# A change to a kernel

A Trainium2 kernel in raw Bass. Each change is traced through the code before it is run; then its result is given, and at the end why.

## The inputs

From the reference program:

~~~python
kernel_name = 'mk_conv_seq_d1_conv_nhwc768_r4_406329'
_drawn_inputs = setup_inputs
def setup_inputs(seed: int=0):
    np.random.seed(seed)
    _w = jnp.asarray
    def _rec_inputs():
        import jax
        import jax.numpy as jnp
        _gk = jax.random.key(seed)
        x = -0.0002221 + 1 * jax.random.normal(jax.random.fold_in(_gk, 1), (8, 16, 16, 192), jnp.float32)
        return x
    x = _rec_inputs()
    def _L0_conv_setup():
        import jax, jax.numpy as jnp
        import numpy as np
        B, H, W, C = (8, 16, 16, 192)
        HEADS = 12
        KD = C // HEADS
        WS = 14
        MLP_DIM = 768
        EPS = 1e-06
        def layer_norm(x, g, b):
            mu = jnp.mean(x, axis=-1, keepdims=True)
            var = jnp.var(x, axis=-1, keepdims=True)
            return (x - mu) * jax.lax.rsqrt(var + EPS) * g + b
        key = jax.random.key(seed)
        ks = jax.random.split(key, 10)
        s = 0.02
        return {'x': jax.random.normal(ks[0], (B, H, W, C), jnp.float32), 'ln1_g': jnp.ones((C,), jnp.float32), 'ln1_b': jnp.zeros((C,), jnp.float32), 'qkv_w': jax.random.normal(ks[1], (C, 3 * C), jnp.float32) * s, 'qkv_b': jnp.zeros((3 * C,), jnp.float32), 'proj_w': jax.random.normal(ks[2], (C, C), jnp.float32) * s, 'proj_b': jnp.zeros((C,), jnp.float32), 'rel_h': jax.random.normal(ks[3], (2 * WS - 1, KD), jnp.float32) * s, 'rel_w': jax.random.normal(ks[4], (2 * WS - 1, KD), jnp.float32) * s, 'ln2_g': jnp.ones((C,), jnp.float32), 'ln2_b': jnp.zeros((C,), jnp.float32), 'mlp_w1': jax.random.normal(ks[5], (C, MLP_DIM), jnp.float32) * s, 'mlp_b1': jnp.zeros((MLP_DIM,), jnp.float32), 'mlp_w2': jax.random.normal(ks[6], (MLP_DIM, C), jnp.float32) * s, 'mlp_b2': jnp.zeros((C,), jnp.float32)}
    _L0_conv_all = _L0_conv_setup()
    _L0_conv_in = {k: v for k, v in _L0_conv_all.items() if k in ('ln1_g', 'ln1_b', 'qkv_w', 'qkv_b', 'proj_w', 'proj_b', 'rel_h', 'rel_w', 'ln2_g', 'ln2_b', 'mlp_w1', 'mlp_b1', 'mlp_w2', 'mlp_b2')}
    del _L0_conv_all
    return {'x': x, 'L0_conv_ln1_g': _L0_conv_in['ln1_g'], 'L0_conv_ln1_b': _L0_conv_in['ln1_b'], 'L0_conv_qkv_w': _L0_conv_in['qkv_w'], 'L0_conv_qkv_b': _L0_conv_in['qkv_b'], 'L0_conv_proj_w': _L0_conv_in['proj_w'], 'L0_conv_proj_b': _L0_conv_in['proj_b'], 'L0_conv_rel_h': _L0_conv_in['rel_h'], 'L0_conv_rel_w': _L0_conv_in['rel_w'], 'L0_conv_ln2_g': _L0_conv_in['ln2_g'], 'L0_conv_ln2_b': _L0_conv_in['ln2_b'], 'L0_conv_mlp_w1': _L0_conv_in['mlp_w1'], 'L0_conv_mlp_b1': _L0_conv_in['mlp_b1'], 'L0_conv_mlp_w2': _L0_conv_in['mlp_w2'], 'L0_conv_mlp_b2': _L0_conv_in['mlp_b2']}
def setup_inputs(seed=0):
    import zlib
    import numpy as np
    out = dict(_drawn_inputs(seed))
    spreads = {'L0_conv_ln1_g': (1.0, 0.6),
     'L0_conv_ln1_b': (0.0, 0.8),
     'L0_conv_qkv_b': (0.0, 0.283),
     'L0_conv_proj_b': (0.0, 0.1),
     'L0_conv_ln2_g': (1.0, 0.6),
     'L0_conv_ln2_b': (0.0, 0.8),
     'L0_conv_mlp_b1': (0.0, 0.279),
     'L0_conv_mlp_b2': (0.0, 0.1)}
    factors = {'L0_conv_qkv_w': 6.735, 'L0_conv_rel_h': 8.0, 'L0_conv_rel_w': 8.0}
    for name, (base, spread) in spreads.items():
        noise = np.random.default_rng([zlib.crc32(name.encode()), seed]).standard_normal(out[name].shape)
        drawn = base * np.exp(spread * noise) if base else spread * noise
        out[name] = jnp.asarray(drawn.astype(out[name].dtype))
    for name, factor in factors.items():
        out[name] = (out[name] * factor).astype(out[name].dtype)
    return out
~~~

## The kernel

This version passes the check below. Parts that the changes do not touch are left out, as marked.

~~~python
from contextlib import ExitStack
import concourse.bass as bass
from concourse import mybir
F32 = mybir.dt.float32
F32R = mybir.dt.float32r
ACT = mybir.ActivationFunctionType
ALU = mybir.AluOpType
AX = mybir.AxisListType
B, H, W, C = 8, 16, 16, 192
HEADS = 12
KD = C // HEADS
WS = 14
MLP = 768
EPS = 1e-6
NIMG = H * W
T = B * NIMG
P = 128
NT = T // P
CHUNK = 512
NCH = T // CHUNK
WIN = WS * WS
HALF = WIN // 2
SIDE = WS * (W - WS)
REST = NIMG - WIN
MAIN = B * WIN
PAIR = 2 * REST
NP = B // 2
PADS = T
KCOLS = T + WIN
R_BIAS = 3 * KD
R_MASK = R_BIAS + 4 * WS
R_MAX = R_MASK + 6
ROWS = R_MAX + 2
MASKED = -1.0e30
A8 = 8
VD = KD + 1
QUAD = 2 * WIN + PAIR
RING = 3
LEAD = 3
def natural(ap, img0, n):
    return ap[:, img0 * NIMG:(img0 + n) * NIMG].rearrange("p (i h w) -> p i h w", i=n, h=H)
def images_of(group):
    first = 4 * (group % 2) + group // 2
    return first, first + 2
def rest(ap):
    return ap[:, MAIN:T].rearrange("p (i t) -> p i t", i=B)
def window_attention_block(nc, x, qkv_w, proj_w, mlp_w1, mlp_w2, vectors, rows, rel, kconst, qconst, selector, ident_in, out):
    x_tiles = x.rearrange("b h w c -> (b h w) c").rearrange("(t p) c -> p t c", p=P)
    out_tiles = out.rearrange("b h w c -> (b h w) c").rearrange("(t p) c -> p t c", p=P)
    with ExitStack() as ctx:
        base = -(-nc.sbuf_base // 32) * 32
        def room(at, *tensors):
            placed = []
            for name, shape, *dt in tensors:
                placed.append(nc.alloc_sbuf_tensor_at(name, shape, dt[0] if dt else F32, offset=at))
                n = 4
                for k in shape[1:]:
                    n *= k
                at += -(-n // 32) * 32
            assert at <= nc.sbuf_usable_end, (at, nc.sbuf_usable_end)
            return at, placed
        def sem(name):
            return ctx.enter_context(nc.semaphore(name))
        ps = ctx.enter_context(nc.psum_tensor("ps", [P, 8, 512], F32))
# ... lines 65 to 73 left out
        split, (hl0, hl1, hl2, bias8, bias4) = room(
            end, ("hl0", [P, 2, T]), ("hl1", [P, 2, KCOLS]), ("hl2", [P, 2, KCOLS]), ("bias8", [P, 2, 2, T]),
            ("bias4", [P, 2, T]))
# ... lines 77 to 83 left out
            ("wp0", [P, C]), ("wp1", [C - P, C]), ("on0", [P, T]), ("rb", [P, 2, C]), ("sel_in", [2 * A8, 2, P]), ("sel", [2 * A8, 2, P], F32R))
        assert late <= split
        gl_at = end + 2 * 4 * NT * C + 3 * 8 * CHUNK + 32
        _, (xt, ht0, ht1, xf0, xf2, xf1, wq0, wq1, relc) = room(
            split, ("xt", [P, 2, 4, C]), ("ht0", [P, T]), ("ht1", [C - P, T]), ("xf0", [P, T]), ("xf2", [P, T]),
            ("xf1", [P, T]), ("wq0", [P, 3 * C]), ("wq1", [C - P, 3 * C]), ("relc", [P, 2, 2 * WS - 1]))
        den_parts = kst.rearrange("p (g l c) -> p g l c", g=4, l=2)
        _, (reld8, reld4, wpe0, wpe1, vb) = room(
            split, ("reld8", [P, 2, 2 * WS - 1, A8]), ("reld4", [P, 2, 2 * WS - 1, HEADS - A8]), ("wpe0", [P, C]),
            ("wpe1", [C - P, C]), ("vb", [P, 2, P]))
        assert 4 * 2 * 4 * C >= 4 * (2 * (2 * WS - 1) * HEADS + 2 * C + 2 * P)
        htw = (bias4[:, 0], bias4[:, 1])
        _, (qop2, kop2, pm, ppad, prest, osb, ot0, ot1) = room(
            split, ("qop2", [ROWS, T], F32R), ("kop2", [ROWS, KCOLS], F32R), ("pm", [HALF, 2, 2, 2 * WIN]),
            ("ppad", [HALF, 2, B * REST]), ("prest", [PAIR, B * REST]), ("osb", [P, 2, QUAD]),
            ("ot0", [P, T]), ("ot1", [C - P, T]))
        _, (on1,) = room(split, ("on1", [C - P, T]))
# ... lines 101 to 117 left out
        x_in = [s["x0_in"], s["x1_in"], s["x2_in"], s["x3_in"]]
        G1A, B1A, G1B, B1B, G2A, B2A, G2B, B2B = range(8)
        BQKV = 8
        BM1 = 11
        SCL = 17
        BV = 20
        def place(h):
            if h < A8:
                return (0, KD * h), (1, KD * h)
            return (2, KD * (h - A8)), (2, 64 + KD * (h - A8))
        def bias_views(v):
            kind, b = v // 4, v % 4
            r0, r1 = (0, 112) if kind < 2 else (0, 56) if kind == 2 else (64, 120)
            bank = ps[r0:r1, 4 + v % 4, :].rearrange("p (j i t) -> p j i t", j=4, i=B)
            n = min(4, WS - 4 * b)
            def places(part):
                main = bias[min(kind, 2)][r0:r1, part]
                r = rest(main)
                main = main[:, 0:MAIN].rearrange("p (i h w) -> p i h w", i=B, h=WS)
                side = r[:, :, 0:SIDE].rearrange("p i (h w) -> p i h w", h=WS)
                low = r[:, :, SIDE:REST].rearrange("p i (h w) -> p i h w", w=W)
                if kind % 2 == 0:
                    main, side, low = (a.rearrange("p i h w -> p h i w") for a in (main, side, low))
                    return main[:, 4 * b:4 * b + n], side[:, 4 * b:4 * b + n], low
                main, side, low = (a.rearrange("p i h w -> p w i h") for a in (main, side, low))
                return main[:, 4 * b:4 * b + n], low[:, 4 * b:4 * b + 4], side
            if kind % 2 == 0:
                src = (bank[:, 0:n, :, 0:WS], bank[:, 0:n, :, WS:W], bank[:, 2:4])
            else:
                src = (bank[:, 0:n, :, 0:WS], bank[:, :, :, WS:H], bank[:, 2:4, :, 0:WS])
            return list(zip(src, places(0), places(1)))[:3 if b == 3 else 2]
        def score_bank(n):
            return (n + (n > 1) + (n > 9)) % 2
        REST_MAX_BANK, MAIN_MAX_BANK = 0, 1
        def spread_bank(j):
            return (1 + j) % 2
        def rest_views(tile_, src):
            o, n = rest(tile_), natural(src, 0, B)
            return ((o[:, :, 0:SIDE].rearrange("p i (h w) -> p i h w", h=WS), n[:, :, 0:WS, WS:W]),
                    (o[:, :, SIDE:REST].rearrange("p i (h w) -> p i h w", w=W), n[:, :, WS:H, :]))
        def output_rows(h):
            dst, r0 = (ot0, KD * h) if h < A8 else (ot1, KD * (h - A8))
            return [(den[32 * (h % 4):32 * (h % 4) + 32, h // 4], osb[KD:P:32, h % 2])] + [
                (dst[r0:r0 + KD, QUAD * j:QUAD * (j + 1)], osb[32 * j:32 * j + KD, h % 2]) for j in range(4)]
        def operands_loaded(h):
            return 16 * sum(5 if n < A8 else 8 for n in range(h % RING, h + 1, RING))
        N_LATE, N_HIDDEN = 6 * 16, 5 * 16
        block = ctx.enter_context(nc.Block())
        @block.sync
        def _(sp):
            def load_x(c):
                sp.dma_start(xt[:, c % 2], x_tiles[:, 4 * c:4 * c + 4, :]).then_inc(x_in[c], 16)
            load_x(0)
            sp.dma_start(ident[:], ident_in).then_inc(s["vec_in"], 16)
            sp.dma_start(vec[:], vectors).then_inc(s["vec_in"], 16)
            load_x(1)
            for wt, r0, r1 in ((wq0, 0, P), (wq1, P, C)):
                for d0, s0, n in ((0, 0, P), (P, C, P), (2 * P, P, C - P), (2 * P + C - P, C + P, 2 * C - P)):
                    sp.dma_start(wt[:, d0:d0 + n], qkv_w[r0:r1, s0:s0 + n]).then_inc(s["w_in"], 16)
            sp.dma_start(kst[R_BIAS:ROWS, :], kconst).then_inc(s["kst_in"], 16)
            sp.dma_start(kst[0:ROWS - R_MASK, :], qconst).then_inc(s["kst_in"], 16)
            for j in range(A8):
                sp.dma_start(relc[KD * j:KD * (j + 1)], rel).then_inc(s["rel_in"], 16)
            def lay_constants(slot):
                k, q = kop[slot].bitcast(F32), qop[slot].bitcast(F32)
                for dst, n, c0, w in ((0, B, 0, WIN), (MAIN, NP, WIN, PAIR), (PADS, 1, WIN + PAIR, WIN)):
                    sp.dma_start(k[R_BIAS:ROWS, dst:dst + n * w].rearrange("p (i t) -> p i t", i=n),
                                 kst[R_BIAS:ROWS, c0:c0 + w].unsqueeze(1).to_broadcast([ROWS - R_BIAS, n, w])
                                 ).then_inc(const_in[slot], 16)
                for dst, c0, w in ((0, 0, 2 * WIN), (MAIN, 2 * WIN, PAIR)):
                    sp.dma_start(q[R_MASK:ROWS, dst:dst + NP * w].rearrange("p (i t) -> p i t", i=NP),
                                 kst[0:ROWS - R_MASK, c0:c0 + w].unsqueeze(1).to_broadcast([ROWS - R_MASK, NP, w])
                                 ).then_inc(const_in[slot], 16)
            def load_operands(h):
                (tq, rq), (tk, rk) = place(h)
                q, k, sl = qop[h % RING].bitcast(F32), kop[h % RING].bitcast(F32), op_in[h % RING]
                if h >= RING:
                    sp.wait_ge(s["st_done"], 6 * (h - RING + 1))
                if h == 0:
                    sp.wait_ge(s["lo_ready"], 18)
                    sp.wait_ge(s["hi_ready"], 12)
                    sp.wait_ge(s["rest_hi_ready"], 6)
                    sp.wait_ge(s["pads_ready"], 4)
                src = hl[tq][rq:rq + KD, :, 0:T]
                sp.dma_start(q[0:2 * KD], src).then_inc(sl, 16)
                sp.dma_start(q[2 * KD:R_BIAS], src[:, 0]).then_inc(sl, 16)
                src = hl[tk][rk:rk + KD]
                sp.dma_start(k[0:2 * KD], src[:, 0:1].to_broadcast([KD, 2, KCOLS])).then_inc(sl, 16)
                sp.dma_start(k[2 * KD:R_BIAS], src[:, 1]).then_inc(sl, 16)
                if h == 0:
                    sp.wait_ge(s["bhi_ready"], 8)
                    sp.wait_ge(s["blo_ready"], 8)
                if h == A8:
                    sp.wait_ge(s["bhi_ready"], 16)
                    sp.wait_ge(s["blo_ready"], 16)
                if h < A8:
                    sp.dma_start(q[R_BIAS:R_MASK], bias8[h:h + A8 * (WS - 1) + 1:A8]).then_inc(sl, 16)
                else:
                    n = HEADS - A8
                    for a_ in range(2):
                        r0 = 64 * a_ + h - A8
                        for l in range(2):
                            sp.dma_start(q[R_BIAS + 2 * a_ + l:R_MASK:4], bias4[r0:r0 + n * (WS - 1) + 1:n, l]).then_inc(sl, 16)
            sp.wait_ge(s["kst_in"], 32)
            lay_constants(0)
            for c in range(2, NCH):
                sp.wait_ge(s["tp_done"], 2 * (c - 1))
                load_x(c)
            lay_constants(1)
            sp.wait_ge(s["tp_done"], 2 * NCH)
            sp.dma_start(wpe0[:], proj_w[0:P]).then_inc(s["wpe_in"], 16)
            sp.dma_start(wpe1[:], proj_w[P:C]).then_inc(s["wpe_in"], 16)
            load_operands(0)
            load_operands(1)
            sp.wait_ge(s["vshift_ready"], 1)
            sp.wait_ge(s["bhi_ready"], 16)
            sp.wait_ge(s["blo_ready"], 16)
            lay_constants(2)
            def load_main_shifts(h):
                sp.wait_ge(s["shift_ready"], 2 * h + 1)
                sp.dma_start(qop[h % RING].bitcast(F32)[R_MAX:ROWS, 0:MAIN], shift[:, h % 2]).then_inc(shift_in[h % 2], 16)
            def load_rest_shifts(h):
                sp.wait_ge(s["shift_ready"], 2 * h + 2)
                sp.dma_start(qop[h % RING].bitcast(F32)[R_MAX:ROWS, MAIN:T], shift_rest[:, h % 2]).then_inc(rest_shift_in[h % 2], 16)
            load_main_shifts(0)
            for h in range(HEADS):
                if h + 2 < HEADS:
                    load_operands(h + 2)
                load_rest_shifts(h)
                if h + 1 < HEADS:
                    load_main_shifts(h + 1)
                if h == HEADS - 3:
# ... lines 250 to 275 left out
        def _(pool):
            g = nc.gpsimd
            n_chain = [0]
            def after(ins):
                n_chain[0] += 1
                ins.then_inc(s["chain_pool"], 1)
                pool.wait_ge(s["chain_pool"], n_chain[0])
            def normalise(c):
                pool.wait_ge(x_in[c], 16)
                pool.wait_ge(s["rstd_ready"], c + 1)
                for k in range(4):
                    t = 4 * c + k
                    g.tensor_scalar(xt[:, c % 2, k], xt[:, c % 2, k], rstd[:, t:t + 1], nmr[:, t:t + 1],
                                    ALU.mult, ALU.add).then_inc(s["xn_ready"], 1)
            def split_lo(m, c):
                pool.wait_ge(s["hi_ready"], 3 * c + m + 1)
                n = slice(2 * c * WIN, 2 * (c + 1) * WIN)
                g.tensor_tensor(lo[m][:, n].rearrange("p (i h w) -> p i h w", i=2, h=WS).bitcast(F32R),
                                natural(xf[m], 2 * c, 2)[:, :, 0:WS, 0:WS],
                                hi[m][:, n].rearrange("p (i h w) -> p i h w", i=2, h=WS),
                                ALU.subtract).then_inc(s["lo_ready"], 1)
            normalise(0)
            normalise(1)
            normalise(2)
            def relative_tables():
                pool.wait_ge(s["rel_in"], 16 * A8)
                pool.wait_ge(s["tp_done"], 2 * NCH)
                for d, nh in ((reld8, A8), (reld4, HEADS - A8)):
                    g.tensor_tensor(d[:].rearrange("p a r j -> p (a r) j"),
                                    relc[:].rearrange("p a r -> p (a r)").unsqueeze(2).to_broadcast([P, 2 * (2 * WS - 1), nh]),
                                    vec[:, 24:24 + nh].unsqueeze(1).to_broadcast([P, 2 * (2 * WS - 1), nh]),
                                    ALU.mult).then_inc(s["reld_ready"], 1)
            for c in range(NCH):
                if c == NCH - 1:
                    relative_tables()
                for m in range(3):
                    split_lo(m, c)
                if c == 0:
                    normalise(3)
            pool.wait_ge(s["bs_ready"], 1)
            def pads(m, n):
                b_ = bs[:, m:m + 1].to_broadcast([P, WIN])
                g.tensor_copy(hi[m][:, PADS:KCOLS].bitcast(F32R), b_).then_inc(s["pads_ready"], 1)
                pool.wait_ge(s["pads_ready"], 2 * n + 1)
                g.tensor_tensor(lo[m][:, PADS:KCOLS].bitcast(F32R), b_, hi[m][:, PADS:KCOLS],
                                ALU.subtract).then_inc(s["pads_ready"], 1)
            pads(1, 0)
            pads(2, 1)
            def store_heads_output(h):
                pool.wait_ge(s["osb_ready"], 2 * (h + 1))
                for dst, src in output_rows(h):
                    pool.dma_start(dst, src).then_inc(o_in[h % 2], 16)
            for h in range(HEADS - 2):
                store_heads_output(h)
# ... lines 330 to 355 left out
        def _(act):
            a = nc.scalar
            def std_of(c):
                act.wait_ge(s["var_ready"], c + 1)
                a.activation(std[:, 4 * c:4 * c + 4], var[:, 4 * c:4 * c + 4], ACT.Sqrt).then_inc(s["std_ready"], 1)
            def channels0(c):
                act.wait_ge(s["tp_done"], 2 * c + 1)
                a.activation(ht0[:, c * CHUNK:(c + 1) * CHUNK], ps[:, c % 2, :], ACT.Identity,
                             scale=vec[:, G1A:G1A + 1], bias=vec[:, B1A:B1A + 1]).then_inc(s["ht0_ready"], 1)
            def unit(m, c):
                u = 3 * c + m
                act.wait_ge(s["proj_done"], u + 1)
                a.activation(xf[m][:, c * CHUNK:(c + 1) * CHUNK], ps[:, 4 + u % 4, :], ACT.Identity,
                             scale=vec[:, SCL + m:SCL + m + 1], bias=bs[:, m:m + 1]).then_inc(s["xf_ready"], 1)
            act.wait_ge(s["vec_in"], 2 * 16)
            std_of(0)
            std_of(1)
            act.wait_ge(s["bs_ready"], 1)
            for c in range(NCH):
                channels0(c)
                if c + 2 < NCH:
                    std_of(c + 2)
                for m in range(3):
                    unit(m, c)
                    if c == NCH - 1:
                        act.wait_ge(s["xf_ready"], 3 * c + m + 1)
                        for o, i in rest_views(hi[m], xf[m]):
                            a.copy(o.bitcast(F32R), i).then_inc(s["rest_hi_ready"], 1)
            def bias_hi(v):
                act.wait_ge(s["bias_done"], v + 1)
                for src, high, _ in bias_views(v):
                    o = a.copy(high.bitcast(F32R), src)
                o.then_inc(s["bhi_ready"], 1)
            for v in range(8):
                bias_hi(v)
            for u in range(10):
                act.wait_ge(s["v_done"], u + 1)
                n = HALF if u < 8 else PAIR
                src = ps[0:n, u % 4, 0:2 * C].rearrange("p (k h d) -> p k h d", k=2, h=HEADS)
                dst = v_main[:, 2 * u:2 * u + 2] if u < 8 else v_rest[:, 2 * (u - 8):2 * (u - 8) + 2]
                for k in range(2):
                    o = a.copy(dst[:, k, :, 0:KD], src[:, k])
                o.then_inc(s["v_ready"], 1)
            act.wait_ge(s["vshift_done"], 1)
            a.copy(vshift[:], ps[:, 2, 0:C]).then_inc(s["vshift_ready"], 1)
            for v in range(8, 16):
                bias_hi(v)
            def main_shifts(h):
                act.wait_ge(s["mt_done"], 2 * h + 1)
                if h >= 2:
                    act.wait_ge(shift_in[h % 2], 16 * (h // 2))
                a.copy(shift[:, h % 2].bitcast(F32R), ps[0:4 * B, MAIN_MAX_BANK, 0:HALF]).then_inc(s["shift_ready"], 1)
            def rest_shifts(h):
                act.wait_ge(s["mt_done"], 2 * h + 2)
                if h >= 2:
                    act.wait_ge(rest_shift_in[h % 2], 16 * (h // 2))
                a.copy(shift_rest[:, h % 2].bitcast(F32R), ps[0:2 * NP, REST_MAX_BANK, 0:PAIR]).then_inc(s["shift_ready"], 1)
# ... lines 413 to 429 left out
            def main_output(h):
                if h >= 2:
                    act.wait_ge(o_in[h % 2], 5 * 16 * (h // 2))
                act.wait_ge(s["pv_done"], 6 * h + 4)
                a.copy(osb[:, h % 2, 0:2 * WIN], ps[:, 6, 0:2 * WIN]).then_inc(s["osb_ready"], 1)
            def rest_output(h):
                act.wait_ge(s["pv_done"], 6 * h + 6)
                a.copy(osb[:, h % 2, 2 * WIN:QUAD], ps[:, 7, 0:PAIR]).then_inc(s["osb_ready"], 1)
            main_shifts(0)
            rest_shifts(0)
            for h in range(HEADS):
                for gi in range(6):
                    exp_group(h, gi)
# ... lines 443 to 453 left out
            def second_std(k):
                n = slice(NT // 2 * k, NT // 2 * (k + 1))
                act.wait_ge(s["st2_var"], k + 1)
                a.activation(std[:, n], var[:, n], ACT.Sqrt).then_inc(s["st2_std"], 1)
# ... lines 458 to 478 left out
        def _(dve):
            v_ = nc.vector
            n_chain = [0]
            def after(ins):
                n_chain[0] += 1
                ins.then_inc(s["chain_dve"], 1)
                dve.wait_ge(s["chain_dve"], n_chain[0])
            def stats_of(src, tiles):
                for t in tiles:
                    o = v_.bn_stats(stats[:, t], src(t))
                after(o)
                for t in tiles:
                    o = v_.bn_aggr(mv[:, t], stats[:, t])
                after(o)
            def rstd_of(t0, t1):
                after(v_.reciprocal(rstd[:, t0:t1], std[:, t0:t1]))
                return v_.scalar_tensor_tensor(nmr[:, t0:t1], mv[:, t0:t1, 0], -1.0, rstd[:, t0:t1], ALU.mult, ALU.mult)
# ... lines 496 to 501 left out
            v_.tensor_tensor(bs[:], vec[:, BQKV:BQKV + 3], vec[:, SCL:SCL + 3], ALU.mult).then_inc(s["bs_ready"], 1)
            def early_stats(c):
                dve.wait_ge(x_in[c], 16)
                stats_of(lambda t: xt[:, c % 2, t - 4 * c], range(4 * c, 4 * c + 4))
                v_.tensor_scalar(var[:, 4 * c:4 * c + 4], mv[:, 4 * c:4 * c + 4, 1], EPS, None,
                                 ALU.add).then_inc(s["var_ready"], 1)
            def early_rstd(c):
                dve.wait_ge(s["std_ready"], c + 1)
                rstd_of(4 * c, 4 * c + 4).then_inc(s["rstd_ready"], 1)
            def channels1(c):
                dve.wait_ge(s["tp_done"], 2 * c + 2)
                v_.tensor_scalar(ht1[:, c * CHUNK:(c + 1) * CHUNK], ps[0:64, 2 + c % 2, :], vec[0:64, G1B:G1B + 1],
                                 vec[0:64, B1B:B1B + 1], ALU.mult, ALU.add).then_inc(s["ht1_ready"], 1)
            def split_hi(m, c):
                dve.wait_ge(s["xf_ready"], 3 * c + m + 1)
                v_.tensor_copy(hi[m][:, 2 * c * WIN:2 * (c + 1) * WIN].rearrange("p (i h w) -> p i h w", i=2, h=WS).bitcast(F32R),
                               natural(xf[m], 2 * c, 2)[:, :, 0:WS, 0:WS]).then_inc(s["hi_ready"], 1)
            def window_order(c):
                dve.wait_ge(s["ht0_ready"], c + 1)
                dve.wait_ge(s["ht1_ready"], c + 1)
                for kc, (ht, r) in enumerate(((ht0, P), (ht1, C - P))):
                    v_.tensor_copy(htw[kc][0:r, 2 * c * WIN:2 * (c + 1) * WIN].rearrange("p (i h w) -> p i h w", i=2, h=WS),
                                   natural(ht, 2 * c, 2)[:, :, 0:WS, 0:WS]).then_inc(s["htw_ready"], 1)
                if c == NCH - 1:
                    for kc, (ht, r) in enumerate(((ht0, P), (ht1, C - P))):
                        for o, i in rest_views(htw[kc][0:r], ht):
                            v_.tensor_copy(o, i).then_inc(s["htw_ready"], 1)
            early_stats(0)
            early_stats(1)
            early_rstd(0)
            for c in range(NCH):
                if c + 1 < NCH:
                    early_rstd(c + 1)
                channels1(c)
                if c + 2 < NCH:
                    early_stats(c + 2)
                window_order(c)
                if c:
                    for m in range(3):
# ... lines 541 to 547 left out
            v_.tensor_copy(vb[:, 0], vec[:, BV:BV + 1].to_broadcast([P, P]))
            v_.tensor_copy(vb[:, 1], vec[:, BV + 1:BV + 2].to_broadcast([P, P])).then_inc(s["vb_ready"], 1)
            def bias_lo(v):
                dve.wait_ge(s["bhi_ready"], v + 1)
                if v == 8:
                    dve.wait_ge(s["v_done"], 10)
                for src, high, low in bias_views(v):
                    o = v_.tensor_tensor(low.bitcast(F32R), src, high, ALU.subtract)
                o.then_inc(s["blo_ready"], 1)
            for v in range(12):
                bias_lo(v)
            def maxima(h, n):
                k, bank = 12 * h + n, score_bank(n)
                dve.wait_ge(s["s_done"], k + 1)
                if n == 0 and h >= 2:
                    dve.wait_ge(s["mt_done"], 2 * (h - 1))
                if n < B:
                    v_.tensor_reduce(nmax[0:HALF, h % 2, 2 * n:2 * n + 2],
                                     ps[0:HALF, bank, 0:2 * WIN].rearrange("p (t k) -> p t k", t=2),
                                     AX.X, ALU.max, negate=True).then_inc(s["max_ready"], 1)
                else:
                    p_ = 2 * B + n - B
                    v_.tensor_reduce(nmax[:, h % 2, p_:p_ + 1], ps[0:PAIR, bank, 0:PAIR + WIN],
                                     AX.X, ALU.max, negate=True).then_inc(s["max_ready"], 1)
            def maxima_parts(high, low, m, n_done):
                dve.wait_ge(s["max_ready"], n_done)
                after(v_.tensor_copy(high.bitcast(F32R), m))
                v_.tensor_tensor(low.bitcast(F32R), m, high, ALU.subtract).then_inc(s["parts_ready"], 1)
            def reciprocal_parts(k):
                after(v_.reciprocal(den[:, k], den[:, k]))
                high, low = den_parts[:, k, 0], den_parts[:, k, 1]
                after(v_.tensor_copy(high.bitcast(F32R), den[:, k]))
                v_.tensor_tensor(low.bitcast(F32R), den[:, k], high, ALU.subtract).then_inc(s["rden_ready"], 1)
            for h in range(HEADS):
                for n in range(B):
                    maxima(h, n)
                    if h == 0 and n % 2:
                        bias_lo(12 + n // 2)
                p_ = parts[:, h % 2]
                maxima_parts(p_[:, 0:2 * B], p_[:, 2 * B:4 * B], nmax[0:HALF, h % 2, 0:2 * B], 12 * h + B)
                for n in range(B, 12):
                    maxima(h, n)
                p_ = parts_rest[:, h % 2]
                maxima_parts(p_[:, 0:NP], p_[:, NP:2 * NP], nmax[:, h % 2, 2 * B:2 * B + NP], 12 * (h + 1))
                if h == HEADS - 2:
                    dve.wait_ge(o_in[0], 5 * 16 * A8 // 2)
                    dve.wait_ge(o_in[1], 5 * 16 * A8 // 2)
                    for k in range(2):
                        reciprocal_parts(k)
            def tokens_of(ap, j):
                n = natural(ap, 2 * j, 2)
                return n[:, :, 0:WS, 0:WS], n[:, :, 0:WS, WS:W], n[:, :, WS:H, :]
            def in_quadrant(ap):
                r = ap[:, 2 * WIN:QUAD].rearrange("p (i t) -> p i t", i=2)
                return (ap[:, 0:2 * WIN].rearrange("p (i h w) -> p i h w", i=2, h=WS),
                        r[:, :, 0:SIDE].rearrange("p i (h w) -> p i h w", h=WS),
                        r[:, :, SIDE:REST].rearrange("p i (h w) -> p i h w", w=W))
            def normalise(k, j):
                dst, src, n = ((on0, ot0, P), (on1, ot1, C - P))[k]
                dve.wait_ge(s["bc_done"], 4 * k + j + 1)
                for d, x1, x2 in zip(tokens_of(dst[0:n], j), in_quadrant(src[0:n, QUAD * j:QUAD * (j + 1)]),
                                     in_quadrant(ps[0:n, spread_bank(j), :])):
                    o = v_.tensor_tensor(d, x1, x2, ALU.mult)
                o.then_inc(s["on_ready"], 1)
            def residual_of_eight(u):
                dve.wait_ge(s["pr8_done"], u + 1)
                dve.wait_ge(s["xpb_ready"], u // 2 + 1)
                v_.tensor_tensor(xres[:, 2 * u:2 * u + 2], ps[:, u % 2, 0:2 * C].rearrange("p (k c) -> p k c", k=2),
                                 xres[:, 2 * u:2 * u + 2], ALU.add).then_inc(s["res_ready"], 1)
# ... lines 617 to 646 left out
            def second_rstd(k):
                dve.wait_ge(s["st2_std"], k + 1)
                rstd_of(NT // 2 * k, NT // 2 * (k + 1)).then_inc(s["st2_rstd"], 1)
# ... lines 650 to 663 left out
            def results(c):
                for u in (2 * c, 2 * c + 1):
                    dve.wait_ge(s["m2_done"], u + 1)
                    dve.wait_ge(s["xb2_ready"], c + 1)
                    v_.tensor_tensor(xn2[:, 2 * u:2 * u + 2], ps[:, 4 + u % 2, 0:2 * C].rearrange("p (k c) -> p k c", k=2),
                                     xres[:, 2 * u:2 * u + 2], ALU.add).then_inc(s["y_ready"], 1)
# ... lines 670 to 680 left out
        def _(pe):
            mm = nc.tensor.matmul
            pe.wait_ge(s["vec_in"], 2 * 16)
            def transposes(c, src, ready, done, banks, evac, n):
                pe.wait_ge(ready, 4 * (c + 1))
                if c >= 2:
                    for e in evac:
                        pe.wait_ge(e, n * (c - 1))
                for k in range(4):
                    o = nc.tensor.transpose(ps[:, banks[0] + c % 2, P * k:P * (k + 1)], src(c, k)[:, 0:P], ident[:])
                o.then_inc(done, 1)
                for k in range(4):
                    o = nc.tensor.transpose(ps[0:64, banks[1] + c % 2, P * k:P * (k + 1)], src(c, k)[:, P:C], ident[:])
                o.then_inc(done, 1)
# ... lines 695 to 704 left out
                        o = mm(ps[:, 4 + u % 4, :], wt[:, P * m:P * (m + 1)], ht[:, cols], start=(k == 0), stop=(k == 1))
                    o.then_inc(s["proj_done"], 1)
            def early_src(c, k):
                return xt[:, c % 2, k]
            for c in range(NCH):
                transposes(c, early_src, s["xn_ready"], s["tp_done"], (0, 2), (s["ht0_ready"], s["ht1_ready"]), 1)
                if c:
                    project(c - 1)
            project(NCH - 1)
            def relative_bias(v):
                kind, b = v // 4, v % 4
                if v == 0:
                    pe.wait_ge(s["reld_ready"], 2)
                    pe.wait_ge(s["xf_ready"], 12)
                if v >= 4:
                    pe.wait_ge(s["blo_ready"], v - 3)
                table, nh = (reld8, A8) if kind < 2 else (reld4, HEADS - A8)
                table = table[:, kind % 2].rearrange("p r j -> p (r j)")
                part = slice(0, 112) if kind < 2 else slice(0, 56) if kind == 2 else slice(64, 120)
                src = natural(xf0 if kind < 2 else xf2, 0, B)
                for j in range(4):
                    idx = 4 * b + j
                    shift0 = WS - 1 - idx % WS
                    r = src[:, :, idx, :] if kind in (0, 2) else src[:, :, :, idx]
                    o = mm(ps[part, 4 + v % 4, P * j:P * (j + 1)], table[:, shift0 * nh:(shift0 + WS) * nh], r,
                           start=True, stop=True)
                o.then_inc(s["bias_done"], 1)
            for v in range(8):
                relative_bias(v)
            for u in range(10):
                if u < 4:
                    pe.wait_ge(s["ht0_ready"], NCH)
                    pe.wait_ge(s["ht1_ready"], NCH)
                if u == 0:
                    pe.wait_ge(s["htw_ready"], 2 * NCH + 4)
                if u >= 4:
                    pe.wait_ge(s["v_ready"], u - 3)
                for k in range(2):
                    n, c0 = (HALF, HALF * (2 * u + k)) if u < 8 else (PAIR, MAIN + PAIR * (2 * (u - 8) + k))
                    for kc, (wt, r) in enumerate(((wq0, P), (wq1, C - P))):
                        o = mm(ps[0:n, u % 4, C * k:C * (k + 1)], htw[kc][0:r, c0:c0 + n], wt[:, 2 * C:3 * C],
                               start=(kc == 0), stop=(kc == 1))
                o.then_inc(s["v_done"], 1)
            pe.wait_ge(s["wpe_in"], 32)
            pe.wait_ge(s["vb_ready"], 1)
            pe.wait_ge(s["v_ready"], 7)
            mm(ps[:, 2, 0:C], vb[:, 0], wpe0[:], start=True, stop=False)
            mm(ps[:, 2, 0:C], vb[0:C - P, 1], wpe1[:], start=False, stop=True).then_inc(s["vshift_done"], 1)
            for v in range(8, 12):
                relative_bias(v)
            def score_piece(h, n):
                k, bank = 12 * h + n, score_bank(n)
                q, kk = qop[h % RING], kop[h % RING]
                if n == 0:
                    pe.wait_ge(op_in[h % RING], operands_loaded(h))
                    pe.wait_ge(const_in[h % RING], 5 * 16)
                    if h == 0:
                        pe.wait_ge(s["v_ready"], 10)
                if n in (2, 10):
                    pe.wait_ge(s["max_ready"], k)
                elif n == 11:
                    pe.wait_ge(s["shift_ready"], 2 * h + 1)
                elif h and n == 3:
                    pe.wait_ge(s["shift_ready"], 2 * h)
                elif k >= 2:
                    pe.wait_ge(s["max_ready"], k - 1)
                if n < B:
                    for t in range(2):
                        o = mm(ps[0:HALF, bank, WIN * t:WIN * (t + 1)],
                               q[0:R_MASK, WIN * n + HALF * t:WIN * n + HALF * (t + 1)],
                               kk[0:R_MASK, WIN * n:WIN * (n + 1)], start=True, stop=True)
                else:
                    c0 = MAIN + PAIR * (n - B)
                    mm(ps[0:PAIR, bank, 0:PAIR], q[0:R_MAX, c0:c0 + PAIR], kk[0:R_MAX, c0:c0 + PAIR], start=True, stop=True)
                    o = mm(ps[0:PAIR, bank, PAIR:PAIR + WIN], q[0:R_MAX, c0:c0 + PAIR], kk[0:R_MAX, PADS:KCOLS],
                           start=True, stop=True)
                o.then_inc(s["s_done"], 1)
            def main_max_rows(h):
                pe.wait_ge(s["max_ready"], 12 * h + 9)
                pe.wait_ge(s["parts_ready"], 2 * h + 1)
                nc.tensor.transpose(ps[0:4 * B, MAIN_MAX_BANK, 0:HALF], parts[:, h % 2, :],
                                    ident[0:HALF, 0:HALF]).then_inc(s["mt_done"], 1)
            def rest_max_rows(h):
                pe.wait_ge(s["parts_ready"], 2 * h + 2)
                if h + 1 < HEADS:
                    pe.wait_ge(s["max_ready"], 12 * (h + 1) + 1)
                nc.tensor.transpose(ps[0:2 * NP, REST_MAX_BANK, 0:PAIR], parts_rest[:, h % 2, :],
                                    ident[0:PAIR, 0:PAIR]).then_inc(s["mt_done"], 1)
# ... lines 793 to 875 left out
            def scores_for_maxima(g):
                h, n = g // 12 + 1, g % 12
                if n == 10 and h < HEADS:
                    main_max_rows(h)
                if n == 2 and h <= HEADS:
                    rest_max_rows(h - 1)
                if h < HEADS:
                    score_piece(h, n)
            for n in range(12):
                score_piece(0, n)
                if n < B and n % 2:
                    relative_bias(12 + n // 2)
                if n == 9:
                    main_max_rows(0)
            for g in range(LEAD):
                scores_for_maxima(g)
            for h in range(HEADS):
# ... lines 893 to 931 left out
            def late_src(c, k):
                return xn2[:, 4 * c + k]
            def second_transposes(c):
                if c == 0:
                    pe.wait_ge(s["osb_ready"], 2 * HEADS)
                    pe.wait_ge(s["on_ready"], 8)
                transposes(c, late_src, s["xn2_ready"], s["tp2_done"], (6, 0), (s["h2h_ready"], s["h2l_ready"]), 2)
# ... lines 939 to 999 left out
    for n, (_, _, cls) in enumerate(cols[WIN:WIN + PAIR]):
        q[R_MASK + cls, 2 * WIN + n] = 1.0
    return k[R_BIAS:], q[R_MASK:]
def kernel(**inputs):
# ... lines 1004 to 1038 left out
    args = {n: nc.dram_tensor(f"in_{n}", a.shape, _mybir.dt.from_np(a.dtype), kind="ExternalInput").ap()
            for n, a in arrays.items()}
    args["out"] = nc.dram_tensor("out_0", (B, H, W, C), _mybir.dt.float32, kind="ExternalOutput").ap()
# ... lines 1042 to 1045 left out
~~~

## The check

Each version is built for the chip and then run in the instruction-level simulator with its race detector on. The run must end, and the outputs must be finite and agree with the reference within bounds. A version can fail by a data race, a semaphore race, a deadlock, NaN or inf, wrong values, a read of memory that it has not written, or a refusal by the build. The simulator fills memory that was never written with NaN and refuses most reads of bytes that still belong to an earlier tile. The race detector takes semaphore waits and drains, with what follows from them, as order. Queue order serves between TensorE's matmuls and transposes, except in the row-tile case below; on another engine it does not order a compute instruction's write after an earlier compute instruction's read, whatever the distance. It also counts as data races, when nothing orders them, two engines on one PSUM bank and 32-partition quadrant, reads included; two matmuls from different row tiles of one tiling mode into one bank and quadrant; and two Pool instructions in which different Q7 cores both read or both write the same 16 partitions, the cores being counted from each operand's start partition. A wait on an engine's compute instruction covers its earlier compute instructions. Most reads of SBUF or PSUM bytes last written under another tensor's name are refused, padding included.

## Change 1, to the kernel above

~~~diff
--- before.py
+++ after.py
@@ -84,14 +84,13 @@
             ("wp0", [P, C]), ("wp1", [C - P, C]), ("on0", [P, T]), ("rb", [P, 2, C]), ("sel_in", [2 * A8, 2, P]), ("sel", [2 * A8, 2, P], F32R))
         assert late <= split
         gl_at = end + 2 * 4 * NT * C + 3 * 8 * CHUNK + 32
-        _, (xt, ht0, ht1, xf0, xf2, xf1, wq0, wq1, relc) = room(
-            split, ("xt", [P, 2, 4, C]), ("ht0", [P, T]), ("ht1", [C - P, T]), ("xf0", [P, T]), ("xf2", [P, T]),
-            ("xf1", [P, T]), ("wq0", [P, 3 * C]), ("wq1", [C - P, 3 * C]), ("relc", [P, 2, 2 * WS - 1]))
+        _, (ht0, ht1, xf0, xf2, xf1, wq0, wq1, relc, reld8, reld4, wpe0, wpe1, vb) = room(
+            split, ("ht0", [P, T]), ("ht1", [C - P, T]), ("xf0", [P, T]), ("xf2", [P, T]),
+            ("xf1", [P, T]), ("wq0", [P, 3 * C]), ("wq1", [C - P, 3 * C]), ("relc", [P, 2, 2 * WS - 1]),
+            ("reld8", [P, 2, 2 * WS - 1, A8]), ("reld4", [P, 2, 2 * WS - 1, HEADS - A8]), ("wpe0", [P, C]),
+            ("wpe1", [C - P, C]), ("vb", [P, 2, P]))
         den_parts = kst.rearrange("p (g l c) -> p g l c", g=4, l=2)
-        _, (reld8, reld4, wpe0, wpe1, vb) = room(
-            split, ("reld8", [P, 2, 2 * WS - 1, A8]), ("reld4", [P, 2, 2 * WS - 1, HEADS - A8]), ("wpe0", [P, C]),
-            ("wpe1", [C - P, C]), ("vb", [P, 2, P]))
-        assert 4 * 2 * 4 * C >= 4 * (2 * (2 * WS - 1) * HEADS + 2 * C + 2 * P)
+        xt = bias8[:, 0].rearrange("p l t -> p (l t)")[:, 0:NT * C].rearrange("p (t c) -> p t c", t=NT)
         htw = (bias4[:, 0], bias4[:, 1])
         _, (qop2, kop2, pm, ppad, prest, osb, ot0, ot1) = room(
             split, ("qop2", [ROWS, T], F32R), ("kop2", [ROWS, KCOLS], F32R), ("pm", [HALF, 2, 2, 2 * WIN]),
@@ -149,6 +148,7 @@
         def score_bank(n):
             return (n + (n > 1) + (n > 9)) % 2
         REST_MAX_BANK, MAIN_MAX_BANK = 0, 1
+        VALUE_BANKS = (2, 3, 6, 7)
         def spread_bank(j):
             return (1 + j) % 2
         def rest_views(tile_, src):
@@ -166,7 +166,7 @@
         @block.sync
         def _(sp):
             def load_x(c):
-                sp.dma_start(xt[:, c % 2], x_tiles[:, 4 * c:4 * c + 4, :]).then_inc(x_in[c], 16)
+                sp.dma_start(xt[:, 4 * c:4 * c + 4], x_tiles[:, 4 * c:4 * c + 4, :]).then_inc(x_in[c], 16)
             load_x(0)
             sp.dma_start(ident[:], ident_in).then_inc(s["vec_in"], 16)
             sp.dma_start(vec[:], vectors).then_inc(s["vec_in"], 16)
@@ -174,6 +174,8 @@
             for wt, r0, r1 in ((wq0, 0, P), (wq1, P, C)):
                 for d0, s0, n in ((0, 0, P), (P, C, P), (2 * P, P, C - P), (2 * P + C - P, C + P, 2 * C - P)):
                     sp.dma_start(wt[:, d0:d0 + n], qkv_w[r0:r1, s0:s0 + n]).then_inc(s["w_in"], 16)
+            load_x(2)
+            load_x(3)
             sp.dma_start(kst[R_BIAS:ROWS, :], kconst).then_inc(s["kst_in"], 16)
             sp.dma_start(kst[0:ROWS - R_MASK, :], qconst).then_inc(s["kst_in"], 16)
             for j in range(A8):
@@ -220,19 +222,11 @@
                             sp.dma_start(q[R_BIAS + 2 * a_ + l:R_MASK:4], bias4[r0:r0 + n * (WS - 1) + 1:n, l]).then_inc(sl, 16)
             sp.wait_ge(s["kst_in"], 32)
             lay_constants(0)
-            for c in range(2, NCH):
-                sp.wait_ge(s["tp_done"], 2 * (c - 1))
-                load_x(c)
             lay_constants(1)
-            sp.wait_ge(s["tp_done"], 2 * NCH)
             sp.dma_start(wpe0[:], proj_w[0:P]).then_inc(s["wpe_in"], 16)
             sp.dma_start(wpe1[:], proj_w[P:C]).then_inc(s["wpe_in"], 16)
             load_operands(0)
             load_operands(1)
-            sp.wait_ge(s["vshift_ready"], 1)
-            sp.wait_ge(s["bhi_ready"], 16)
-            sp.wait_ge(s["blo_ready"], 16)
-            lay_constants(2)
             def load_main_shifts(h):
                 sp.wait_ge(s["shift_ready"], 2 * h + 1)
                 sp.dma_start(qop[h % RING].bitcast(F32)[R_MAX:ROWS, 0:MAIN], shift[:, h % 2]).then_inc(shift_in[h % 2], 16)
@@ -240,10 +234,16 @@
                 sp.wait_ge(s["shift_ready"], 2 * h + 2)
                 sp.dma_start(qop[h % RING].bitcast(F32)[R_MAX:ROWS, MAIN:T], shift_rest[:, h % 2]).then_inc(rest_shift_in[h % 2], 16)
             load_main_shifts(0)
+            load_rest_shifts(0)
+            sp.wait_ge(s["vshift_ready"], 1)
+            sp.wait_ge(s["bhi_ready"], 16)
+            sp.wait_ge(s["blo_ready"], 16)
+            lay_constants(2)
             for h in range(HEADS):
                 if h + 2 < HEADS:
                     load_operands(h + 2)
-                load_rest_shifts(h)
+                if h:
+                    load_rest_shifts(h)
                 if h + 1 < HEADS:
                     load_main_shifts(h + 1)
                 if h == HEADS - 3:
@@ -285,7 +285,7 @@
                 pool.wait_ge(s["rstd_ready"], c + 1)
                 for k in range(4):
                     t = 4 * c + k
-                    g.tensor_scalar(xt[:, c % 2, k], xt[:, c % 2, k], rstd[:, t:t + 1], nmr[:, t:t + 1],
+                    g.tensor_scalar(xt[:, 4 * c + k], xt[:, 4 * c + k], rstd[:, t:t + 1], nmr[:, t:t + 1],
                                     ALU.mult, ALU.add).then_inc(s["xn_ready"], 1)
             def split_lo(m, c):
                 pool.wait_ge(s["hi_ready"], 3 * c + m + 1)
@@ -294,24 +294,19 @@
                                 natural(xf[m], 2 * c, 2)[:, :, 0:WS, 0:WS],
                                 hi[m][:, n].rearrange("p (i h w) -> p i h w", i=2, h=WS),
                                 ALU.subtract).then_inc(s["lo_ready"], 1)
-            normalise(0)
-            normalise(1)
-            normalise(2)
             def relative_tables():
                 pool.wait_ge(s["rel_in"], 16 * A8)
-                pool.wait_ge(s["tp_done"], 2 * NCH)
                 for d, nh in ((reld8, A8), (reld4, HEADS - A8)):
                     g.tensor_tensor(d[:].rearrange("p a r j -> p (a r) j"),
                                     relc[:].rearrange("p a r -> p (a r)").unsqueeze(2).to_broadcast([P, 2 * (2 * WS - 1), nh]),
                                     vec[:, 24:24 + nh].unsqueeze(1).to_broadcast([P, 2 * (2 * WS - 1), nh]),
                                     ALU.mult).then_inc(s["reld_ready"], 1)
             for c in range(NCH):
-                if c == NCH - 1:
-                    relative_tables()
+                normalise(c)
+            relative_tables()
+            for c in range(NCH):
                 for m in range(3):
                     split_lo(m, c)
-                if c == 0:
-                    normalise(3)
             pool.wait_ge(s["bs_ready"], 1)
             def pads(m, n):
                 b_ = bs[:, m:m + 1].to_broadcast([P, WIN])
@@ -368,13 +363,11 @@
                 a.activation(xf[m][:, c * CHUNK:(c + 1) * CHUNK], ps[:, 4 + u % 4, :], ACT.Identity,
                              scale=vec[:, SCL + m:SCL + m + 1], bias=bs[:, m:m + 1]).then_inc(s["xf_ready"], 1)
             act.wait_ge(s["vec_in"], 2 * 16)
-            std_of(0)
-            std_of(1)
+            for c in range(NCH):
+                std_of(c)
             act.wait_ge(s["bs_ready"], 1)
             for c in range(NCH):
                 channels0(c)
-                if c + 2 < NCH:
-                    std_of(c + 2)
                 for m in range(3):
                     unit(m, c)
                     if c == NCH - 1:
@@ -391,14 +384,14 @@
             for u in range(10):
                 act.wait_ge(s["v_done"], u + 1)
                 n = HALF if u < 8 else PAIR
-                src = ps[0:n, u % 4, 0:2 * C].rearrange("p (k h d) -> p k h d", k=2, h=HEADS)
+                src = ps[0:n, VALUE_BANKS[u % 4], 0:2 * C].rearrange("p (k h d) -> p k h d", k=2, h=HEADS)
                 dst = v_main[:, 2 * u:2 * u + 2] if u < 8 else v_rest[:, 2 * (u - 8):2 * (u - 8) + 2]
                 for k in range(2):
                     o = a.copy(dst[:, k, :, 0:KD], src[:, k])
                 o.then_inc(s["v_ready"], 1)
             act.wait_ge(s["vshift_done"], 1)
             a.copy(vshift[:], ps[:, 2, 0:C]).then_inc(s["vshift_ready"], 1)
-            for v in range(8, 16):
+            for v in range(8, 12):
                 bias_hi(v)
             def main_shifts(h):
                 act.wait_ge(s["mt_done"], 2 * h + 1)
@@ -436,6 +429,8 @@
                 act.wait_ge(s["pv_done"], 6 * h + 6)
                 a.copy(osb[:, h % 2, 2 * WIN:QUAD], ps[:, 7, 0:PAIR]).then_inc(s["osb_ready"], 1)
             main_shifts(0)
+            for v in range(12, 16):
+                bias_hi(v)
             rest_shifts(0)
             for h in range(HEADS):
                 for gi in range(6):
@@ -502,7 +497,7 @@
             v_.tensor_tensor(bs[:], vec[:, BQKV:BQKV + 3], vec[:, SCL:SCL + 3], ALU.mult).then_inc(s["bs_ready"], 1)
             def early_stats(c):
                 dve.wait_ge(x_in[c], 16)
-                stats_of(lambda t: xt[:, c % 2, t - 4 * c], range(4 * c, 4 * c + 4))
+                stats_of(lambda t: xt[:, t], range(4 * c, 4 * c + 4))
                 v_.tensor_scalar(var[:, 4 * c:4 * c + 4], mv[:, 4 * c:4 * c + 4, 1], EPS, None,
                                  ALU.add).then_inc(s["var_ready"], 1)
             def early_rstd(c):
@@ -527,14 +522,12 @@
                         for o, i in rest_views(htw[kc][0:r], ht):
                             v_.tensor_copy(o, i).then_inc(s["htw_ready"], 1)
             early_stats(0)
-            early_stats(1)
-            early_rstd(0)
+            for c in range(1, NCH):
+                early_stats(c)
+                early_rstd(c - 1)
+            early_rstd(NCH - 1)
             for c in range(NCH):
-                if c + 1 < NCH:
-                    early_rstd(c + 1)
                 channels1(c)
-                if c + 2 < NCH:
-                    early_stats(c + 2)
                 window_order(c)
                 if c:
                     for m in range(3):
@@ -554,7 +547,7 @@
                 for src, high, low in bias_views(v):
                     o = v_.tensor_tensor(low.bitcast(F32R), src, high, ALU.subtract)
                 o.then_inc(s["blo_ready"], 1)
-            for v in range(12):
+            for v in range(8):
                 bias_lo(v)
             def maxima(h, n):
                 k, bank = 12 * h + n, score_bank(n)
@@ -581,14 +574,19 @@
             for h in range(HEADS):
                 for n in range(B):
                     maxima(h, n)
-                    if h == 0 and n % 2:
-                        bias_lo(12 + n // 2)
+                    if h == 0 and n >= 6:
+                        bias_lo(n + 2)
                 p_ = parts[:, h % 2]
                 maxima_parts(p_[:, 0:2 * B], p_[:, 2 * B:4 * B], nmax[0:HALF, h % 2, 0:2 * B], 12 * h + B)
                 for n in range(B, 12):
                     maxima(h, n)
+                    if h == 0:
+                        bias_lo(n + 2)
                 p_ = parts_rest[:, h % 2]
                 maxima_parts(p_[:, 0:NP], p_[:, NP:2 * NP], nmax[:, h % 2, 2 * B:2 * B + NP], 12 * (h + 1))
+                if h == 0:
+                    bias_lo(14)
+                    bias_lo(15)
                 if h == HEADS - 2:
                     dve.wait_ge(o_in[0], 5 * 16 * A8 // 2)
                     dve.wait_ge(o_in[1], 5 * 16 * A8 // 2)
@@ -705,7 +703,7 @@
                         o = mm(ps[:, 4 + u % 4, :], wt[:, P * m:P * (m + 1)], ht[:, cols], start=(k == 0), stop=(k == 1))
                     o.then_inc(s["proj_done"], 1)
             def early_src(c, k):
-                return xt[:, c % 2, k]
+                return xt[:, 4 * c + k]
             for c in range(NCH):
                 transposes(c, early_src, s["xn_ready"], s["tp_done"], (0, 2), (s["ht0_ready"], s["ht1_ready"]), 1)
                 if c:
@@ -718,6 +716,8 @@
                     pe.wait_ge(s["xf_ready"], 12)
                 if v >= 4:
                     pe.wait_ge(s["blo_ready"], v - 3)
+                if v in (10, 11):
+                    pe.wait_ge(s["v_ready"], 10)
                 table, nh = (reld8, A8) if kind < 2 else (reld4, HEADS - A8)
                 table = table[:, kind % 2].rearrange("p r j -> p (r j)")
                 part = slice(0, 112) if kind < 2 else slice(0, 56) if kind == 2 else slice(64, 120)
@@ -731,35 +731,35 @@
                 o.then_inc(s["bias_done"], 1)
             for v in range(8):
                 relative_bias(v)
-            for u in range(10):
-                if u < 4:
+            def values(u):
+                if u == 0:
                     pe.wait_ge(s["ht0_ready"], NCH)
                     pe.wait_ge(s["ht1_ready"], NCH)
-                if u == 0:
                     pe.wait_ge(s["htw_ready"], 2 * NCH + 4)
+                if u in (2, 3):
+                    pe.wait_ge(s["blo_ready"], u + 5)
                 if u >= 4:
                     pe.wait_ge(s["v_ready"], u - 3)
                 for k in range(2):
                     n, c0 = (HALF, HALF * (2 * u + k)) if u < 8 else (PAIR, MAIN + PAIR * (2 * (u - 8) + k))
                     for kc, (wt, r) in enumerate(((wq0, P), (wq1, C - P))):
-                        o = mm(ps[0:n, u % 4, C * k:C * (k + 1)], htw[kc][0:r, c0:c0 + n], wt[:, 2 * C:3 * C],
+                        o = mm(ps[0:n, VALUE_BANKS[u % 4], C * k:C * (k + 1)], htw[kc][0:r, c0:c0 + n], wt[:, 2 * C:3 * C],
                                start=(kc == 0), stop=(kc == 1))
                 o.then_inc(s["v_done"], 1)
-            pe.wait_ge(s["wpe_in"], 32)
-            pe.wait_ge(s["vb_ready"], 1)
-            pe.wait_ge(s["v_ready"], 7)
-            mm(ps[:, 2, 0:C], vb[:, 0], wpe0[:], start=True, stop=False)
-            mm(ps[:, 2, 0:C], vb[0:C - P, 1], wpe1[:], start=False, stop=True).then_inc(s["vshift_done"], 1)
-            for v in range(8, 12):
-                relative_bias(v)
+            def values_bias():
+                pe.wait_ge(s["wpe_in"], 32)
+                pe.wait_ge(s["vb_ready"], 1)
+                pe.wait_ge(s["v_ready"], 9)
+                mm(ps[:, 2, 0:C], vb[:, 0], wpe0[:], start=True, stop=False)
+                mm(ps[:, 2, 0:C], vb[0:C - P, 1], wpe1[:], start=False, stop=True).then_inc(s["vshift_done"], 1)
+            for u in range(4):
+                values(u)
             def score_piece(h, n):
                 k, bank = 12 * h + n, score_bank(n)
                 q, kk = qop[h % RING], kop[h % RING]
                 if n == 0:
                     pe.wait_ge(op_in[h % RING], operands_loaded(h))
                     pe.wait_ge(const_in[h % RING], 5 * 16)
-                    if h == 0:
-                        pe.wait_ge(s["v_ready"], 10)
                 if n in (2, 10):
                     pe.wait_ge(s["max_ready"], k)
                 elif n == 11:
@@ -882,11 +882,17 @@
                 if h < HEADS:
                     score_piece(h, n)
             for n in range(12):
+                if n == 10:
+                    main_max_rows(0)
                 score_piece(0, n)
-                if n < B and n % 2:
-                    relative_bias(12 + n // 2)
-                if n == 9:
-                    main_max_rows(0)
+                if n < 6:
+                    values(n + 4)
+                if n == 5:
+                    values_bias()
+                if n >= 6:
+                    relative_bias(n + 2)
+            for v in (14, 15):
+                relative_bias(v)
             for g in range(LEAD):
                 scores_for_maxima(g)
             for h in range(HEADS):
~~~

### Trace

**Step 1. Hunks in order.**
- `room(...)`: `xt` leaves the region at `split`. `reld8, reld4, wpe0, wpe1, vb` get bytes of their own after `relc`. `xt` becomes a view of `bias8[:, 0]`, shape [P, 16, 192].
- `VALUE_BANKS = (2, 3, 6, 7)`: the value products leave banks 0 and 1.
- SP: `load_x(2)` and `load_x(3)` are early. The `tp_done` waits go. `load_rest_shifts(0)` comes before `lay_constants(2)`.
- Pool: all of `normalise`, then `relative_tables` without its `tp_done` wait, then `split_lo`.
- ACT: all `std_of` first. `bias_hi(12..15)` follows `main_shifts(0)`.
- DVE: all statistics first. `bias_lo(8..15)` is spread through head 0's maxima.
- PE: `values(0..3)`, then `values(4..9)`, `values_bias` and `relative_bias(8..12)` sit between head 0's score pieces, and `relative_bias(13..15)` follow the last of them.

**Step 2. Does the view fit?** `bias8[:, 0]` holds 2 * 2048 = 4096 floats per partition and the view needs 16 * 192 = 3072. The split of the free dimension is contiguous. At `split`: 5 * 8192 + 2 * 2304 + 224 + 1728 + 864 + 768 + 768 + 1024 = 50944 bytes, against 6144 + 40960 + 4608 + 224 = 51936 before. The region shrinks.

**Step 3. Who overwrites `xt`?** `bias_hi(0)` writes the bias halves on ACT after `act.wait_ge(s["bias_done"], v + 1)`. That PE instruction follows all transposes, which waited on `xn_ready` from Pool, which waited on `rstd_ready` from DVE after `bn_stats`. The x loads precede those through `x_in[c]`. All readers and writers are ordered, and the tensor's name is `bias8` on both sides. `load_operands(0)` reads `bias8` only after `bhi_ready` 8 and `blo_ready` 8.

**Step 4. New overlaps at `split`.** Offsets now: ht0 0, ht1 8192, xf0 16384, xf2 24576, xf1 32768, wq0 40960, wq1 43264, relc 45568, reld8 45792, reld4 47520, wpe0 48384, wpe1 49152, vb 49920. Over them lie qop2 0, kop2 8192, pm 17184, ppad 23456, prest 27296, osb 29216, ot0 33312, and ot1 41504 to 49696.
- qop2 and kop2 cover ht0, ht1 and the head of xf0. `lay_constants(2)` waits for `bhi_ready` 16 and `blo_ready` 16, hence all bias products. Pool's reads of `xf` were covered by `lo_ready` 18.
- pm, ppad and prest cover xf0 and xf2, which `relative_bias(15)` still reads. ACT passes `bias_hi(15)`, so `bias_done` 16, before `rest_shifts(0)` and `exp_group(0, ...)`.
- ot0 and ot1 cover wq, reld and wpe. They are written after `osb_ready` 2, which needs `pv_done`, later on PE than `values_bias` and `relative_bias(15)`.
`exp_group` is left out; its place on ACT is printed.

**Step 5. Removed `tp_done` waits.** They guarded `reld*`, `wpe*` and the x slots against `xt`. `reld*`, `wpe*` and `vb` no longer share bytes with any early tensor listed, and x has 16 distinct tiles. `relative_tables` reads `vec` with no `vec_in` wait. Pool has passed `rstd_ready`, which follows `std_ready`, which ACT raised after `vec_in` 32. Slot 1's constants may land earlier; the placement of that slot is left out, so nothing is concluded from it.

**Step 6. The early phase.** DVE: stats 0, stats 1, rstd 0, stats 2, rstd 1, stats 3, rstd 2, rstd 3. ACT produces std 0..3 from `var_ready` 1..4 with no other need than `vec_in` 32. `x_in[2]` and `x_in[3]` depend on no compute. Pool then normalises. PE's third transposes need `ht0_ready` 1 and `ht1_ready` 1, the first channel steps. Pool's `relative_tables` needs only DMAs. No cycle.

**Step 7. Banks of the values.** u = 0, 1 use banks 2, 3, last holding transposes; u = 0 waits `ht1_ready` 4. u = 2 uses bank 6, last v = 6: `blo_ready` 7. u = 3 uses bank 7: `blo_ready` 8. u = 4 waits `v_ready` 1 and u = 9 waits 6, each the evacuation of u - 4. `values_bias` in bank 2 follows u = 8: `v_ready` 9. v = 8, 9 in banks 4, 5 wait `blo_ready` 5, 6. v = 10, 11 in banks 6, 7 wait `v_ready` 10 besides. Score banks 0 and 1 no longer meet the values, so the removed `v_ready` wait guarded nothing there. Bank 0's last reader was ACT, closed by `ht0_ready` 4.

**Step 8. Does `htw` survive?** It is `bias4`. `bias_hi(8)` needs `bias_done` 9, and `relative_bias(8)` at n = 6 follows `values(9)` at n = 5. `bias_lo(8)` also waits `v_done` 10. The writes follow the last read.

**Step 9. Head 0 by hand.**
- n = 0: `op_in[0]` full, `const_in[0]` 80; piece 0, then `values(4)`. n = 2 waits `max_ready` 2. n = 5: piece 5, `values(9)`, `values_bias`; its `wpe_in` was issued before `load_operands(0)`.
- n = 6: piece 6, v = 8. DVE after maxima 6 does `bias_lo(8)`, needing `bhi_ready` 9. ACT reaches that after ten value copies and `vshift`, all of whose products are issued.
- n = 7: v = 9; n = 8: v = 10; n = 9: v = 11. DVE interleaves lo 9, the main parts, lo 10, lo 11.
- n = 10: `main_max_rows(0)` waits `max_ready` 9 and `parts_ready` 1. Both come after lo 9, already available. Piece 10 waits `max_ready` 10, then v = 12 waits `blo_ready` 9.
- n = 11: piece 11 waits `shift_ready` 1. ACT gives it after `bias_hi(11)` and `mt_done` 1. DVE's lo 12, before maxima 11, needs `bias_hi(12)`, which needs v = 12, issued at n = 10. v = 13 waits `blo_ready` 10.
- v = 14 and 15 wait `blo_ready` 11 and 12, done after maxima 8 and 9. DVE's lo 13 follows maxima 11; lo 14 and 15 follow the rest parts.
No engine waits on something behind itself.

**Step 10. Is the rest shift reachable before `lay_constants(2)`?** `load_rest_shifts(0)` waits `shift_ready` 2, from `mt_done` 2, from `rest_max_rows(0)` at g = 2. That needs `max_ready` 13, so piece (1, 0), whose operands and constants are in slot 1, already loaded. Slot 2 is not needed. SP then meets `bhi_ready` 16 and `blo_ready` 16.

**Step 11. Can later products hit banks 4 to 7 while lo 14 or 15 reads them?** `rest_max_rows(0)` runs inside the LEAD pieces and waits `max_ready` 13. Maxima (1, 0) follows lo 15 on DVE, so every later PE write is ordered. The `vshift` read of bank 2 is covered by `blo_ready` 9 at v = 12. The value tiles are covered for later readers by `v_ready` 10 at v = 10.

**Step 12. Weighing.** No fault found. The riskiest new access is the exponentials' tiles over `xf2` while bias products still run; `bias_hi(15)` ahead of `rest_shifts(0)` on ACT closes it. The unseen placement of the slots leaves some doubt. The forecast is that the version passes.

Verdict before the run: it passes the check (chance of passing: 85 in 100).

### Result

The version passed the check.

## Why change 1 passed

A near version failed with a data race:

~~~text
PsumBankConflict: PSUM bank conflict (core 0): PE WRITE(ps) and the earlier Activation READ(ps) both use PSUM bank 6, partitions 0-31, and nothing orders them: the earlier instruction is Activation instruction #41 and engine PE is only synchronized with Activation instructions through #35.
Prior Instruction I-592 : ACT TensorCopy out=[dt.float32r@bias8_76_set+5700:[[8192, 112], [1, 4], [60, 8], [16, 2]]] in=[dt.float32@ps_set+3086:[[4096, 112], [16, 32], [1, 2]]]  update:S[bhi_ready]++1
[cut]
~~~

From that version to this one:

~~~diff
--- before.py
+++ after.py
@@ -717,4 +717,6 @@
                 if v >= 4:
                     pe.wait_ge(s["blo_ready"], v - 3)
+                if v in (10, 11):
+                    pe.wait_ge(s["v_ready"], 10)
                 table, nh = (reld8, A8) if kind < 2 else (reld4, HEADS - A8)
                 table = table[:, kind % 2].rearrange("p r j -> p (r j)")
@@ -735,4 +737,6 @@
                     pe.wait_ge(s["ht1_ready"], NCH)
                     pe.wait_ge(s["htw_ready"], 2 * NCH + 4)
+                if u in (2, 3):
+                    pe.wait_ge(s["blo_ready"], u + 5)
                 if u >= 4:
                     pe.wait_ge(s["v_ready"], u - 3)
~~~

The weakest place is the move of the value products from banks 0 to 3 to `VALUE_BANKS = (2, 3, 6, 7)`. Banks 6 and 7 last held bias products 6 and 7, which ACT (`bias_hi`) and DVE (`bias_lo`) still read. `if u in (2, 3): pe.wait_ge(s["blo_ready"], u + 5)` closes this. `blo_ready` 7 or 8 means `bias_lo(6)` or `bias_lo(7)` is done, and each of those first waited on `bhi_ready` 7 or 8.

The near version lacks that wait. Its message names an ACT read at `ps_set+3086`, which is 6 * 512 + 14. The output `bias8` +5700 is 4096 + 1568 + 28 + 8, so the read is the second copy of `bias_hi(6)`. PE's last `blo_ready` wait there is 4, at v = 7, which covers ACT through `bias_hi(3)`. Two copies each for v = 4, 5 and 6 lead from #35 to #41. The PE write is not named; it is likely `values(2)`.

The deciding rule is in the stated check and on the PSUM page: two engines on one bank and quadrant need an order.

The other added wait, `v_ready` 10 at v = 10 and 11, is implied for these banks. `values_bias` already waited for `v_ready` 9, while banks 6 and 7 were last used by u = 6 and 7. A version without it alone is not run.

On a chip. No chip run of this version is shown, and a pass in the simulator leaves that open.

The trace in hindsight. The forecast was right. Step 7 decided it: "u = 2 uses bank 6, last v = 6: `blo_ready` 7" is the very order whose absence raised the near version's conflict. Step 12 names another access as riskiest, the exponentials over `xf2`; its order through `bias_hi(15)` holds as printed. The byte sums 50944 and 51936, the offsets and the semaphore counts of step 9 recount correctly. Step 4 rested partly on the left-out `exp_group`, and step 5 left the placement of slot 1 open. The pass settles both for the simulator.

To carry over. When matmul outputs move to other PSUM banks, list for each new bank the last reader on every engine, and find the PE wait whose count covers that reader before the first new write.
